# A change to a kernel

A Trainium2 kernel in raw Bass. Each change is traced through the code before it is run; then its result is given, and at the end why.

## The inputs

From the reference program:

~~~python
kernel_name = 'mk_xattn_ffn_d2_seqx_r8_a9e6c0'
~~~

The reference program's inputs, by name, type and shape:

~~~text
x: float32 [32, 128, 128]
ctx_1024: float32 [32, 120, 128]
mask_BxS2_bk0: bool [32, 120]
mask_1x1xSxS2_ik0: int32 [1, 1, 128, 120]
L0_xattn_ln_x_w: float32 [128]
L0_xattn_ln_x_b: float32 [128]
L0_xattn_ln_l_w: float32 [128]
L0_xattn_ln_l_b: float32 [128]
L0_xattn_Wq: float32 [128, 512]
L0_xattn_Wkv: float32 [128, 1024]
L0_xattn_q_scale: float32 [64]
L0_xattn_k_scale: float32 [64]
L0_xattn_Wo: float32 [512, 128]
L0_xattn_ln_o_w: float32 [128]
L0_xattn_ln_o_b: float32 [128]
L0_ffn_Wm: float32 [1536, 128]
L0_ffn_Wp: float32 [128, 1536]
L0_ffn_Wc1: float32 [32, 128]
L0_ffn_Wc2: float32 [1536, 32]
L1_xattn_w_q: float32 [128, 128]
L1_xattn_w_k: float32 [128, 128]
L1_xattn_w_v: float32 [128, 128]
L1_xattn_w_o: float32 [128, 128]
L1_ffn_g1: float32 [128]
L1_ffn_Wq: float32 [128, 128]
L1_ffn_Wdkv: float32 [128, 64]
L1_ffn_Wuk: float32 [64, 128]
L1_ffn_Wuv: float32 [64, 128]
L1_ffn_Wo: float32 [128, 128]
L1_ffn_g2: float32 [128]
L1_ffn_gate_w: float32 [128, 8]
L1_ffn_w1: float32 [8, 128, 256]
L1_ffn_w2: float32 [8, 256, 128]
~~~

## The kernel

This version passes the check below. Parts that the changes do not touch are left out, as marked.

~~~python
from contextlib import ExitStack, contextmanager
import concourse.bass as bass
from concourse import mybir
ALU = mybir.AluOpType
ACT = mybir.ActivationFunctionType
AX = mybir.AxisListType
F32 = mybir.dt.float32
BF16 = mybir.dt.bfloat16
I32 = mybir.dt.int32
U32 = mybir.dt.uint32
U8 = mybir.dt.uint8
P = 128
B = 32
D = 128
# ... lines 15 to 17 left out
LN_EPS = 1e-5
RMS_EPS = 1e-6
LAT = 64
# ... lines 21 to 24 left out
FIRST = 4
def wait(eng, sem, value):
    if isinstance(value, int) and value <= 0:
        return
    eng.wait_ge(sem, value)
# ... lines 30 to 32 left out
    def sem(name):
        given.append(nc.alloc_semaphore(f"{phase}_{name}"))
        return given[-1]
# ... lines 36 to 43 left out
        def sb(name, shape, dt=F32, stack=ctx):
            return stack.enter_context(nc.sbuf_tensor(name, shape, dt))
        X = sb("X", [P, B, D])
        X2 = sb("X2", [P, B, D])
        X3 = sb("X3", [P, B, D])
        stats6 = sb("stats6", [P, B, 6])
        mean = sb("mean", [P, B])
        rstd = sb("rstd", [P, B])
        rms = sb("rms", [P, B])
        mhalf = sb("mhalf", [P, B])
        small = sb("small", [P, 4, B])
        ident = sb("ident", [P, P])
        ident_bf = sb("ident_bf", [P, P], BF16)
        ones = sb("ones", [P, P])
        cols = sb("cols", [P, 8])
        LNX_W, LNX_B, LNL_W, LNL_B, QS, KS, G1, G2 = (cols[:, i:i + 1] for i in range(8))
# ... lines 60 to 71 left out
        psum = ctx.enter_context(nc.psum_tensor("psum", [P, 8, 512], F32))
# ... lines 73 to 96 left out
def inverse_roots(pool, out, of, mhalf, some):
    return pool.tensor_tensor(out[:, some], of[:, some], mhalf[0:of.shape[0], some], ALU.pow)
def softmax_units(nc, st, new_sem, psum, H, K, pt_plan, score, bank4_free, bank5_free, ident, tag):
    def sem(name):
        return [new_sem(f"{name}{u}") for u in range(2)]
    def sb(name, shape, dt=F32):
        return st.enter_context(nc.sbuf_tensor(f"{tag}_{name}", shape, dt))
    HB = H // 2
    n_max = [sb(f"n_max{u}", [P, H]) for u in range(2)]
    sums = [sb(f"sums{u}", [P, H]) for u in range(2)]
    r_sums = [sb(f"r_sums{u}", [P, H]) for u in range(2)]
    probs = [sb(f"probs{u}", [P, H, K]) for u in range(2)]
    probsT = [sb(f"probsT{u}", [P, 2, 4, P]) for u in range(2)]
    scored = sem("scored")
# ... lines 111 to 115 left out
    pt0_copied = sem("pt0_copied")
    pt1_copied = sem("pt1_copied")
    pv_done = sem("pv_done")
# ... lines 119 to 163 left out
def run_entries(eng, body, before_loop=None):
    body(0, 0, first=True)
    if before_loop:
        before_loop()
    with eng.Fori(0, B // 2 - 2) as i:
        body(2 * i + 1, 1)
        body(2 * i + 2, 0)
    body(B - 3, 1)
    body(B - 2, 0, after=False)
    body(B - 1, 1, after=False, next_=False)
def l0_attention(nc, psum, X, stats6, mean, rstd, mhalf, small, ident, ident_bf, ones, cols,
                 later_weights, x_in, cols_in, ctx_in, keep_in, lnow_in, lnob_in, wq_in, wkv_in, wo_in):
    H, HD = 8, 64
    K = C + P
# ... lines 178 to 180 left out
        def sb(name, shape, dt=F32):
            return st.enter_context(nc.sbuf_tensor(name, shape, dt))
        sem = sems.enter_context(signals(nc, "l0"))
# ... lines 184 to 190 left out
        wq = sb("wq", [D, INNER])
        wkv = sb("wkv", [D, 2 * INNER])
        wo = sb("wo", [P, 4, D])
# ... lines 194 to 201 left out
        c_loaded = [sem(f"c_loaded{g}") for g in range(NG)]
# ... lines 203 to 213 left out
        var_ready = sem("var_ready")
        scales_made = sem("scales_made")
# ... lines 216 to 306 left out
        cell = {}
# ... lines 308 to 326 left out
        pt_plan = ([(j, 0, C) for j in range(4)], [(j, C, P) for j in range(4)])
        r_wide = [sb(f"r_wide{u}", [P, 4, HD]) for u in range(2)]
        r_spread = sb("r_spread", [P, 2, P])
        outT = sb("outT", [P, 4, P])
        sum_repeated = [sem(f"sum_repeated{u}") for u in range(2)]
        r_turned = [sem(f"r_turned{u}") for u in range(2)]
        r_copied = [sem(f"r_copied{u}") for u in range(2)]
        out_scaled = [sem(f"out_scaled{u}") for u in range(2)]
        projected = sem("projected")
        projection_taken = sem("projection_taken")
        def bank4_free(pe, n, u):
            wait(pe, r_copied[1 - u], n if u == 0 else n + 1)
        def bank5_free(pe, n, u):
            if u == 0:
                wait(pe, projection_taken, n)
            else:
                wait(pe, out_scaled[0], n + 1)
        t = softmax_units(nc, st, sem, psum, 4, K, pt_plan, score, bank4_free, bank5_free, ident, "l0")
        pv_done, probsT = t["pv_done"], t["probsT"]
        def invert_sums(dve, n, u):
            t["dve_invert"](dve, n, u)
            wait(dve, r_turned[u], n)
            dve.tensor_copy(r_wide[u][:, :, :], t["r_sums"][u][:, :].unsqueeze(2).broadcast_to([P, 4, HD])).then_inc(sum_repeated[u], 1)
        def turn_sums(pe, n, u):
            wait(pe, sum_repeated[u], n + 1)
            wait(pe, t["pt0_copied"][u], n + 1)
            for b in range(2):
                tr = pe.transpose(psum[:, 4, b * P:(b + 1) * P],
                                  r_wide[u][:, 2 * b:2 * b + 2, :].rearrange("p h w -> p (h w)"), ident[:, :])
            tr.then_inc(r_turned[u], 1)
        def copy_sums(act, n, u):
            wait(act, r_turned[u], n + 1)
            wait(act, out_scaled[1 - u], n if u == 0 else n + 1)
            act.copy(r_spread[:, :, :], psum[:, 4, 0:2 * P].rearrange("p (b q) -> p b q", b=2)).then_inc(r_copied[u], 1)
# ... lines 361 to 371 left out
        def scale_out(dve, n, u):
            wait(dve, pv_done[u], n + 1)
            wait(dve, r_copied[u], n + 1)
            if u == 0:
                wait(dve, projected, n)
            dve.tensor_tensor(outT[:, 2 * u:2 * u + 2, :], psum[:, 5, 0:256].rearrange("p (b q) -> p b q", b=2),
                              r_spread[:, :, :], ALU.mult).then_inc(out_scaled[u], 1)
        def project(pe, n):
            wait(pe, out_scaled[1], n + 1)
            for c in range(4):
                mm = pe.matmul(psum[:, 5, 0:D], outT[:, c, :], wo[:, c, :], start=(c == 0), stop=(c == 3))
            mm.then_inc(projected, 1)
# ... lines 384 to 421 left out
                def scores(n, u, par, banks=(0, 1)):
                    cell["par"] = par
                    for bank in banks:
                        t["pe_scores"](pe, n, u, bank)
# ... lines 426 to 646 left out
                    pool.tensor_tensor(xs, xs, y_wb[:, :], ALU.add).then_inc(s["x_added"], 1)
                def body(n, par, first=False, next_=True, after=True):
                    if not first:
                        finish(n - 1)
                        add(n - 1)
                    if after:
                        norm_qk(n + 2)
# ... lines 654 to 665 left out
def l0_ffn(nc, psum, X, X2, XN, stats6, mean, rstd, mhalf, small, ident, ones, weights):
    with ExitStack() as sems, ExitStack() as st:
        def sb(name, shape, dt=F32):
            return st.enter_context(nc.sbuf_tensor(name, shape, dt))
# ... lines 670 to 672 left out
        earlier = sb("earlier", [P, P])
# ... lines 674 to 677 left out
            zn=sb("zn", [P, GB, D]), zT=sb("zT", [D, GB * P]), hT=[sb(f"hT{i}", [P, GB * P]) for i in range(4)],
            yT=sb("yT", [D, GB * P]), pool4=sb("pool4", [D, GB]))
        with signals(nc, "ffn") as sem:
            var_ready, router_consts = sem("var_ready"), sem("router_consts")
# ... lines 682 to 731 left out
def entries(n, count=1):
    return slice(n, n + count) if isinstance(n, int) else bass.ds(n, count)
# ... lines 734 to 743 left out
    zn, zT, hT, yT, pool4 = (bufs[k] for k in ("zn", "zT", "hT", "yT", "pool4"))
    ring = 3
    with ExitStack() as sems, ExitStack() as st:
        sem = sems.enter_context(signals(nc, f"ffn_step{step}"))
# ... lines 748 to 752 left out
        multiplied = [sem(f"multiplied{f}") for f in range(chunks)]
# ... lines 754 to 758 left out
        x_added = sem("ffn_x_added")
        x_stats = sem("ffn_x_stats")
        all_scales = sem("all_scales")
        rstd = scales[0] if scales else None
# ... lines 763 to 880 left out
            def body(g, first=False, final=False):
                for k, f in enumerate(range(1, chunks, 2) if maskT is None else range(chunks)):
                    activate(g, f)
                    if k == 0 and not final:
                        load_in(g + 1)
                if not first:
                    write_out(g - 1)
                pool_out(g)
# ... lines 889 to 897 left out
def wait_apart(eng, sem, value, met):
    eng.wait_ge(met, 1)
    wait(eng, sem, value)
def route(nc, psum, pooledT, wc1, wc2, same_entry, earlier, history, maskT, done, ident, ones, flag, step):
    with ExitStack() as sems, ExitStack() as st:
        def sb(name, shape, dt=F32):
            return st.enter_context(nc.sbuf_tensor(f"{name}_{step}", shape, dt))
        sem = sems.enter_context(signals(nc, f"route{step}"))
# ... lines 906 to 942 left out
        def _(pe):
            with where_not_done(pe, flag):
                pe.matmul(psum[0:32, 0, 0:B], wc1[:, :], pooledT[:, :], start=True, stop=True).then_inc(z_done, 1)
                pe.wait_ge(z_taken, 1)
                for q in range(4):
                    mm = pe.matmul(psum[32 * q:32 * q + 32, 1, 0:Q4], zr[:, :], wc2[:, q * Q4:(q + 1) * Q4], start=True, stop=True)
# ... lines 949 to 971 left out
        def _(dve):
            at = [0]
# ... lines 974 to 977 left out
            with where_not_done(dve, flag):
# ... lines 979 to 981 left out
                dve.tensor_scalar(hit[:, :], logits[:, :], 0.0, None, ALU.is_ge, ALU.add, accum_out=count[:, 0:1]).then_inc(counted, 1)
# ... lines 983 to 1008 left out
                with dve.Fori(0, DIGITS // UNROLL) as i:
# ... lines 1010 to 1014 left out
                at[0] += DIGITS * per_digit
                then(dve.memset(bits[:, 0:1], 1))
                count_trials(at[0], 1, DIGITS)
                at[0] += 3
                then(dve.memset(digit[:, :], 0.0))
                then(dve.tensor_tensor(threshold[:, :], found[:, :].bitcast(F32), sign[:, :], ALU.mult))
                then(dve.tensor_scalar(equal[:, :], logits[:, :], threshold[:, :], None, ALU.is_equal, ALU.add, accum_out=count[:, 1:2]))
                dve.tensor_scalar(hit[:, :], logits[:, :], threshold[:, :], None, ALU.is_gt, ALU.add,
                                  accum_out=count[:, 0:1]).then_inc(counted, 1)
                dve.wait_ge(totalled, DIGITS + 3)
                dve.tensor_scalar(need[:, :], total, -1.0, float(F_ITER), ALU.mult, ALU.add)
                then(dve.tensor_copy(offset[:, :], psum[:, 3, 0:1]))
                then(dve.memset(u[:, :], 1.0))
                then(dve.tensor_tensor_scan(rank[:, :], u[:, :], equal[:, :], offset[:, :], ALU.mult, ALU.add))
                then(dve.scalar_tensor_tensor(equal[:, :], rank[:, :], need[:, :], equal[:, :], ALU.is_le, ALU.mult))
                then(dve.tensor_tensor(chosen[:, :], hit[:, :], equal[:, :], ALU.add))
                then(dve.tensor_tensor(combined[:, :], history[:, :], chosen[:, :], ALU.max))
                then(dve.tensor_tensor(hit[:, :], combined[:, :], history[:, :], ALU.subtract))
                then(dve.tensor_copy(history[:, :], combined[:, :]))
                dve.tensor_scalar(combined[:, :], hit[:, :], 1.0, None, ALU.mult, ALU.add, accum_out=count[:, 0:1]).then_inc(mask_ready, 1)
                dve.wait_ge(mask_turned, 1)
                dve.tensor_copy(maskT[:, :, :], psum[:, 5, 0:3 * P].rearrange("p (j c) -> p j c", j=3))
# ... lines 1037 to 1042 stand in the diff
    H, HD = 16, 8
    K = C if l1 else P
    G1 = cols[:, 6:7]
    with ExitStack() as sems, ExitStack() as st:
        def sb(name, shape, dt=F32):
            return st.enter_context(nc.sbuf_tensor(f"{kind}_{name}", shape, dt))
        sem = sems.enter_context(signals(nc, kind))
        wq, wk, wv, wo = (weights[k] for k in ("wq", "wk", "wv", "wo"))
# ... lines 1051 to 1071 stand in the diff
                    pool.memset(bias[:, :], 0.0).then_inc(made, 1)
                pool.memset(own_rows[:, :], 1.0).then_inc(made, 1)
                n = 1 if l1 else 2
                pool.wait_ge(made, n)
                if not l1:
                    pool.affine_select(out=bias[:, :], in_=bias[:, :], compare_op=ALU.is_ge, fill=-1e9, base=0,
                                       pattern=[[-1, K]], channel_multiplier=1)
                pool.affine_select(out=own_rows[:, :], in_=own_rows[:, :], compare_op=ALU.is_ge, fill=0.0, base=0,
# ... lines 1080 to 1086 stand in the diff
                    inverse_roots(pool, scale, small[:, 1, :], mhalf, slice(0, FIRST))
        zn = sb("zn16", [P, D])
# ... lines 1089 to 1346 stand in the diff
                    for tile, src in moe_weights:
                        sp.dma_start(tile[...], src).then_inc(moe_weights_loaded, 16)
                    sp.wait_ge(moe_weights_loaded, 16 * len(moe_weights))
            else:
# ... lines 1351 to 1357 stand in the diff
                    with sp.Fori(0, B // 2 - 1) as i:
                        load(2 * i + 2, 0)
                        load(2 * i + 3, 1)
def moe(nc, psum, X2, X3, stats6, mean, rms, mhalf, small, ident, cols, weights, out):
    NE, HID, HALVES = 8, 256, 2
    G2 = cols[:, 7:8]
    N = GB * P
    with ExitStack() as sems, ExitStack() as st:
        def sb(name, shape, dt=F32):
            return st.enter_context(nc.sbuf_tensor(name, shape, dt))
        sem = sems.enter_context(signals(nc, "moe"))
        w1, w2, gate = (weights[k] for k in ("w1", "w2", "gate"))
        index = sb("index", [P, NE])
        step, var_ready, iota_made = sem("moments_step"), sem("var_ready"), sem("iota_made")
        index_i = sb("index_i", [P, NE], I32)
        with nc.Block() as block:
            @block.vector
            def _(dve):
                moments(dve, stats6, mean, small, step)
                dve.tensor_tensor(small[:, 0, :], mean[:, :], mean[:, :], ALU.mult).then_inc(var_ready, 1)
                dve.wait_ge(var_ready, 1)
                dve.tensor_tensor(small[:, 1, :], small[:, 0, :], small[:, 3, :], ALU.add).then_inc(var_ready, 1)
                dve.wait_ge(var_ready, 2)
                dve.tensor_scalar(small[:, 2, :], small[:, 1, :], RMS_EPS, None, ALU.add).then_inc(var_ready, 1)
# ... lines 1382 to 1384 left out
            def _(pool):
                pool.iota(index_i[:, :], pattern=[[1, NE]], base=0, channel_multiplier=0).then_inc(iota_made, 1)
                pool.wait_ge(var_ready, 3)
                inverse_roots(pool, rms, small[:, 2, :], mhalf, slice(0, GB))
# ... lines 1389 to 1400 left out
        RING = 4
# ... lines 1402 to 1417 left out
        with nc.Block() as block:
            @block.tensor
            def _(pe):
                def turn_input(g):
                    wait(pe, s["h_made"], g + 1)
                    wait(pe, s["h_copied"], g)
                    for b in range(GB):
                        tr = pe.transpose(psum[:, 0, b * P:(b + 1) * P], hn[:, b, :], ident[:, :])
                    tr.then_inc(s["h_turned"], 1)
                def ask_gate(g, par):
                    wait(pe, s["h_copied"], g + 1)
                    wait(pe, s["logits_copied"], g)
                    for b in range(GB):
                        mm = pe.matmul(psum[:, 1, b * NE:(b + 1) * NE], hT[par][:, b * P:(b + 1) * P], gate[:, :],
# ... lines 1432 to 1439 left out
                def down(g, e):
# ... lines 1441 to 1443 left out
                    for b in range(GB):
                        for half in range(HALVES):
                            i = 2 * e + half
                            mm = pe.matmul(psum[:, 5 + e % 2, b * D:(b + 1) * D], hid[i % RING][:, b * P:(b + 1) * P], w2[:, i, :],
                                           start=(half == 0), stop=(half == HALVES - 1))
                    mm.then_inc(expert[e], 1)
                def body(g, par, final=False):
                    for i in range(NC_):
                        up(g, par, i)
                        if i % 2 == 1 and i >= 3:
                            down(g, (i - 3) // 2)
                        if i == 7 and not final:
                            turn_input(g + 1)
                        if i == 9 and not final:
                            ask_gate(g + 1, 1 - par)
                    down(g, NE - 1)
# ... lines 1460 to 1593 left out
    T = lambda n: f(np.asarray(i[n]).T)
# ... lines 1595 to 1620 left out
~~~

## The check

Each version is built for the chip and then run in the instruction-level simulator with its race detector on. The run must end, and the outputs must be finite and agree with the reference within bounds. A version can fail by a data race, a semaphore race, a deadlock, NaN or inf, wrong values, a read of memory that it has not written, or a refusal by the build. The simulator fills memory that was never written with NaN and refuses most reads of bytes that still belong to an earlier tile.

## Change 1, to the kernel above

~~~diff
--- before.py
+++ after.py
@@ -1037,6 +1037,16 @@
                 then(dve.tensor_scalar(novelty[:, :], psum[:, 6, 0:1], 1.0 / (B * F_ITER), None, ALU.mult))
                 then(dve.tensor_scalar(little[:, :], novelty[:, :], 0.7, None, ALU.is_lt))
                 then(dve.tensor_copy(done[:, :], little[:, :]))
+def run_steps(eng, body):
+    for n in range(-2, 4):
+        body(n, n % 2)
+    with eng.Fori(0, B // 2 - 4) as i:
+        body(2 * i + 4, 0)
+        body(2 * i + 5, 1)
+    for n in range(B - 4, B + 2):
+        body(n, n % 2)
+def there(n):
+    return not isinstance(n, int) or 0 <= n < B
 def attention16(nc, kind, psum, XI, XO, stats6, mean, rstd, mhalf, small, ident, ident_bf, ones, cols,
                 weights, ctxT_in, moe_weights):
     l1 = kind == "l1"
@@ -1051,21 +1061,33 @@
         wdkv = None if l1 else weights["wdkv"]
         bias = sb("bias", [P, K], BF16)
         own_rows = sb("own_rows", [P, H])
+        own_slots = sb("own_slots", [P, 4])
         scale = sb("scale", [P, B])
+        V = [sb(f"V{i}", [P, 4 * (P + HD)]) for i in range(2)]
+        ONE = sb("ONE", [P, 4 * (32 + HD)])
         step = sem("moments_step")
         var_ready = sem("var_ready")
-        all_scales = sem("all_scales")
+        one_zeroed = sem("one_zeroed")
+        rows_made = sem("rows_made")
         made = sem("made")
         with nc.Block() as block:
             @block.vector
             def _(dve):
+                dve.memset(ONE[:, :], 0.0).then_inc(one_zeroed, 1)
                 moments(dve, stats6, mean, small, step)
                 dve.tensor_scalar(small[:, 0, :], small[:, 3, :], LN_EPS, None, ALU.add).then_inc(var_ready, 1)
                 if l1:
                     dve.tensor_scalar(bias[:, :], weights["mask"][:, :], 0.0, -2e9, ALU.is_equal, ALU.mult)
-                    return
-                dve.tensor_scalar(small[:, 1, :], small[:, 3, :], 1.0 + RMS_EPS, RMS_EPS * LN_EPS, ALU.mult,
-                                  ALU.add).then_inc(var_ready, 1)
+                else:
+                    dve.tensor_scalar(small[:, 1, :], small[:, 3, :], 1.0 + RMS_EPS, RMS_EPS * LN_EPS, ALU.mult,
+                                      ALU.add).then_inc(var_ready, 1)
+                dve.wait_ge(one_zeroed, 1)
+                for slot in range(4):
+                    dve.memset(ONE[:, slot * (32 + HD):slot * (32 + HD) + HD], 1.0)
+                for q in range(2):
+                    dve.memset(V[q][:, :], 0.0)
+                dve.wait_ge(rows_made, 1)
+                dve.tensor_reduce(own_slots[:, :], own_rows[:, :].rearrange("p (t s) -> p s t", t=4), AX.X, ALU.add)
             @block.gpsimd
             def _(pool):
                 if not l1:
@@ -1080,7 +1102,7 @@
                                    pattern=[[-HD, H]], channel_multiplier=1).then_inc(made, 1)
                 pool.wait_ge(made, n + 1)
                 pool.affine_select(out=own_rows[:, :], in_=own_rows[:, :], compare_op=ALU.is_ge, fill=0.0, base=HD - 1,
-                                   pattern=[[HD, H]], channel_multiplier=-1)
+                                   pattern=[[HD, H]], channel_multiplier=-1).then_inc(rows_made, 1)
                 pool.wait_ge(var_ready, 1 if l1 else 2)
                 inverse_roots(pool, rstd, small[:, 0, :], mhalf, slice(0, FIRST))
                 if not l1:
@@ -1089,258 +1111,308 @@
         zT = sb("zT16", [D, P])
         cT = [sb(f"cT{i}", [D, C]) for i in range(2)]
         latT = sb("latT", [LAT, P])
-        kT = sb("kT", [P, K])
-        QT = [sb(f"QT{i}", [P, P]) for i in range(2)]
-        KX = [sb(f"KX{i}", [P, H, K]) for i in range(2)]
-        V = [sb(f"V{i}", [P, 4 * (P + HD)]) for i in range(2)]
-        names = ("z_made z_turned z_copied q_proj q_copied lat_copied k_proj v_proj k_copied v_copied k_spread x_added x_stats "
-                 "v_zeroed").split()
-        s = {name: sem(name) for name in names}
+        qT = sb("qT", [P, P])
+        kT = [sb(f"kT{i}", [P, K]) for i in range(2)]
+        QX = [sb(f"QX{i}", [P, 4, P]) for i in range(2)]
+        n_max = [sb(f"n_max{i}", [P, H]) for i in range(2)]
+        probs = [sb(f"probs{i}", [P, H, K]) for i in range(2)]
+        probsT = sb("probsT", [P, 4, 4, P])
+        r_sums = sb("r_sums", [P, P])
+        outT = sb("outT", [P, P])
+        z_made = sem("z_made")
+        z_turned = sem("z_turned")
+        z_copied = sem("z_copied")
+        x_out_made = sem("x_out_made")
+        scales_made = sem("scales_made")
+        q_proj = sem("q_proj")
+        lat_copied = sem("lat_copied")
+        kv_proj = sem("kv_proj")
+        q_copied = sem("q_copied")
+        k_copied = sem("k_copied")
+        v_copied = sem("v_copied")
+        q_spread = sem("q_spread")
+        scored = sem("scored")
+        max_a_taken = sem("max_a_taken")
+        max_b_taken = sem("max_b_taken")
+        b_shifted = sem("b_shifted")
+        a_exp_done = sem("a_exp_done")
+        b_exp_done = sem("b_exp_done")
+        turned = [sem(f"turned{g}") for g in range(4)]
+        copied = [sem(f"copied{g}") for g in range(4)]
+        multiplied = [sem(f"multiplied{g}") for g in range(4)]
+        sums_inverted = sem("sums_inverted")
+        out_scaled = sem("out_scaled")
+        projected = sem("projected")
+        projection_added = sem("projection_added")
+        x_stats = sem("x_stats")
         c_loaded = [sem(f"c_loaded{i}") for i in range(2)]
         moe_weights_loaded = sem("moe_weights_loaded")
-        cell = {}
-        def score(pe, n, u, c):
-            par = cell["par"]
-            wait(pe, s["q_copied"], n + 1)
-            wait(pe, s["k_spread"], n + 1)
-            pe.matmul(psum[:, 2 * u + c, 0:4 * K], ident_bf[:, :], bias[:, :].unsqueeze(1).broadcast_to([P, 4, K]),
-                      start=True, stop=False, skip_group_check=True)
-            h = 8 * u + 4 * c
-            return pe.matmul(psum[:, 2 * u + c, 0:4 * K], QT[par][:, :], KX[par][:, h:h + 4, :].rearrange("p h k -> p (h k)"),
-                             start=False, stop=True, skip_group_check=True)
-        pt_plan = ([(j, 0, K) for j in range(4)], [(4 + j, 0, K) for j in range(4)])
-        r_wide = sb("r_wide", [P, 4, 4, HD])
-        r_spread = sb("r_spread", [P, P])
-        first_half = sb("first_half", [P, P])
-        both_halves = sb("both_halves", [P, P])
-        outT = sb("outT", [P, P])
-        sum_repeated = [sem(f"sum_repeated{u}") for u in range(2)]
-        r_turned = sem("r_turned")
-        r_copied = sem("r_copied")
-        half_taken = sem("half_taken")
-        halves_added = sem("halves_added")
-        out_scaled = sem("out_scaled")
-        projected = sem("projected")
-        projection_taken = sem("projection_taken")
-        def bank4_free(pe, n, u):
-            if u == 0:
-                wait(pe, r_copied, n)
-            else:
-                wait(pe, t["pt0_copied"][0], n + 1)
-        def bank5_free(pe, n, u):
-            if u == 0:
-                wait(pe, projection_taken, n)
-            else:
-                wait(pe, half_taken, n + 1)
-        t = softmax_units(nc, st, sem, psum, 8, K, pt_plan, score, bank4_free, bank5_free, ident, kind)
-        pv_done, probsT = t["pv_done"], t["probsT"]
-        def invert_sums(dve, n, u):
-            t["dve_invert"](dve, n, u)
-            wait(dve, r_turned, n)
-            by_tile = t["r_sums"][u][:, :].rearrange("p (s t) -> p t s", t=4).unsqueeze(3).broadcast_to([P, 4, 2, HD])
-            dve.tensor_copy(r_wide[:, :, 2 * u:2 * u + 2, :], by_tile).then_inc(sum_repeated[u], 1)
-        def turn_sums(pe, n):
-            for u in range(2):
-                wait(pe, sum_repeated[u], n + 1)
-            wait(pe, t["pt0_copied"][1], n + 1)
-            pe.transpose(psum[:, 4, 0:P], r_wide[:, :, :, :].rearrange("p t s d -> p (t s d)"), ident[:, :]).then_inc(r_turned, 1)
-        def copy_sums(dve, n):
-            wait(dve, r_turned, n + 1)
-            wait(dve, out_scaled, n)
-            dve.tensor_copy(r_spread[:, :], psum[:, 4, 0:P]).then_inc(r_copied, 1)
-        def multiply_v(pe, n, u, par):
-            wait(pe, t["pt0_copied"][u], n + 1)
-            wait(pe, t["pt1_copied"][u], n + 1)
-            for slot in (2 * u, 2 * u + 1):
-                for tile in range(4):
-                    mm = pe.matmul(psum[32 * tile:32 * tile + 32, 5, 0:P], V[par][0:K, slot * P + 32 * tile:slot * P + 32 * tile + 32],
-                                   probsT[u][0:K, slot - 2 * u, tile, :], start=(slot == 2 * u), stop=(slot == 2 * u + 1),
-                                   skip_group_check=True)
-            mm.then_inc(pv_done[u], 1)
-        def take_first_half(dve, n):
-            wait(dve, pv_done[0], n + 1)
-            wait(dve, halves_added, n)
-            dve.tensor_copy(first_half[:, :], psum[:, 5, 0:P]).then_inc(half_taken, 1)
-        def scale_out(dve, n):
-            wait(dve, pv_done[1], n + 1)
-            wait(dve, half_taken, n + 1)
-            wait(dve, out_scaled, n)
-            dve.tensor_tensor(both_halves[:, :], psum[:, 5, 0:P], first_half[:, :], ALU.add).then_inc(halves_added, 1)
-            wait(dve, halves_added, n + 1)
-            wait(dve, r_copied, n + 1)
-            wait(dve, projected, n)
-            dve.tensor_tensor(outT[:, :], both_halves[:, :], r_spread[:, :], ALU.mult).then_inc(out_scaled, 1)
-        def project(pe, n):
-            wait(pe, out_scaled, n + 1)
-            pe.matmul(psum[:, 5, 0:D], outT[:, :], wo[:, :], start=True, stop=True).then_inc(projected, 1)
+        def row(T, n):
+            return T[:, entries(n), :].rearrange("p a d -> p (a d)")
+        def copy_input(eng, m):
+            if there(m):
+                wait(eng, z_turned, m + 1)
+                wait(eng, q_proj, m)
+                if l1:
+                    eng.tensor_copy(zT[:, :], psum[:, 7, 0:P]).then_inc(z_copied, 1)
+                else:
+                    eng.activation(zT[:, :], psum[:, 7, 0:P], ACT.Copy, scale=G1).then_inc(z_copied, 1)
+        def copy_group(copy, eng, n, g):
+            if there(n):
+                wait(eng, turned[g], n + 1)
+                wait(eng, multiplied[g], n)
+                copy(probsT[0:K, g, :, :], psum[0:K, 4 + g % 2, :].rearrange("k (j q) -> k j q", j=4)).then_inc(copied[g], 1)
+        def copy_values(copy, eng, m, par):
+            if there(m):
+                wait(eng, kv_proj, m + 1)
+                wait(eng, multiplied[3], m - 1)
+                placed = V[par][0:K, :].rearrange("k (s c) -> k s c", s=4)[:, :, 0:P].rearrange("k s (t w) -> k s t w", w=32)
+                copy(placed[:, :, :, 0:HD],
+                     psum[0:K, 7, 3 * P:4 * P].rearrange("k (s t d) -> k s t d", s=4, d=HD)).then_inc(v_copied, 1)
         with nc.Block() as block:
             @block.tensor
             def _(pe):
                 def turn_input(m):
-                    wait(pe, s["z_made"], m + 1)
-                    wait(pe, s["k_copied"], m)
-                    pe.transpose(psum[:, 6, 0:P], zn[:, :], ident[:, :]).then_inc(s["z_turned"], 1)
+                    if there(m):
+                        wait(pe, z_made, m + 1)
+                        wait(pe, q_copied, m)
+                        wait(pe, k_copied, m)
+                        wait(pe, v_copied, m)
+                        pe.transpose(psum[:, 7, 0:P], zn[:, :], ident[:, :]).then_inc(z_turned, 1)
                 def project_q(m):
-                    wait(pe, s["z_copied"], m + 1)
-                    wait(pe, s["v_copied"], m)
-                    if not l1:
-                        pe.matmul(psum[0:LAT, 7, P:2 * P], wdkv[:, :], zT[:, :], start=True, stop=True)
-                    pe.matmul(psum[:, 7, 0:P], wq[:, :], zT[:, :], start=True, stop=True).then_inc(s["q_proj"], 1)
-                def project_k(m, par):
-                    if l1:
-                        wait(pe, c_loaded[par], m // 2 * 16 + 16)
-                        pe.matmul(psum[:, 6, 0:K], wk[:, :], cT[par][:, :], start=True, stop=True).then_inc(s["k_proj"], 1)
-                    else:
-                        wait(pe, s["lat_copied"], m + 1)
-                        pe.matmul(psum[:, 6, 0:K], wk[:, :], latT[:, :], start=True, stop=True).then_inc(s["k_proj"], 1)
-                def values(m, par):
-                    wait(pe, s["q_copied"], m + 1)
-                    pe.matmul(psum[0:K, 7, 0:P], cT[par][:, :] if l1 else latT[:, :], wv[:, :], start=True,
-                              stop=True).then_inc(s["v_proj"], 1)
-                def scores(n, u, par, banks=(0, 1)):
-                    cell["par"] = par
-                    for bank in banks:
-                        t["pe_scores"](pe, n, u, bank)
-                def body(n, par, first=False, next_=True, after=True):
-                    if after:
-                        turn_input(n + 2)
-                    if next_:
-                        values(n + 1, 1 - par)
-                    t["pe_turn_probs0"](pe, n, 0)
-                    if not first:
-                        project(pe, n - 1)
-                    if next_:
-                        scores(n + 1, 0, 1 - par, (0,))
-                    t["pe_turn_probs1"](pe, n, 0)
-                    if next_:
-                        scores(n + 1, 0, 1 - par, (1,))
-                    if after:
-                        project_q(n + 2)
-                    multiply_v(pe, n, 0, par)
-                    t["pe_turn_probs0"](pe, n, 1)
-                    if after:
-                        project_k(n + 2, par)
-                    if next_:
-                        scores(n + 1, 1, 1 - par, (0,))
-                    t["pe_turn_probs1"](pe, n, 1)
-                    if next_:
-                        scores(n + 1, 1, 1 - par, (1,))
-                    turn_sums(pe, n)
-                    multiply_v(pe, n, 1, par)
-                def prepare(m):
-                    turn_input(m)
-                    project_q(m)
-                    project_k(m, m)
-                prepare(0)
-                values(0, 0)
-                scores(0, 0, 0)
-                scores(0, 1, 0)
-                prepare(1)
-                wait(pe, s["k_copied"], 2)
-                run_entries(pe, body)
-                project(pe, B - 1)
+                    if there(m):
+                        wait(pe, z_copied, m + 1)
+                        if not l1:
+                            pe.matmul(psum[0:LAT, 7, 2 * P:3 * P], wdkv[:, :], zT[:, :], start=True, stop=True)
+                        pe.matmul(psum[:, 7, P:2 * P], wq[:, :], zT[:, :], start=True, stop=True).then_inc(q_proj, 1)
+                def project_kv(m, par):
+                    if there(m):
+                        if l1:
+                            wait(pe, c_loaded[par], (m - par) * 8 + 16)
+                            source = cT[par]
+                        else:
+                            wait(pe, lat_copied, m + 1)
+                            wait(pe, q_copied, m + 1)
+                            source = latT
+                        at = 2 * P if l1 else 0
+                        pe.matmul(psum[:, 7, at:at + K], wk[:, :], source[:, :], start=True, stop=True)
+                        pe.matmul(psum[0:K, 7, 3 * P:4 * P], source[:, :], wv[:, :], start=True, stop=True).then_inc(kv_proj, 1)
+                def scores(n, par):
+                    if there(n):
+                        wait(pe, q_spread, n + 1)
+                        wait(pe, k_copied, n + 1)
+                        wait(pe, a_exp_done, n)
+                        wait(pe, b_shifted, n)
+                        for t in range(4):
+                            pe.matmul(psum[:, t, 0:4 * K], ident_bf[:, :], bias[:, :].unsqueeze(1).broadcast_to([P, 4, K]),
+                                      start=True, stop=False, skip_group_check=True)
+                        for s in range(4):
+                            for t in range(4):
+                                mm = pe.matmul(psum[:, t, s * K:(s + 1) * K], QX[par][32 * t:32 * t + 32, s, :],
+                                               kT[par][32 * t:32 * t + 32, :], start=False, stop=(s == 3),
+                                               skip_group_check=True)
+                        mm.then_inc(scored, 1)
+                def turn_group(n, par, g):
+                    if there(n):
+                        wait(pe, a_exp_done if g < 2 else b_exp_done, n + 1)
+                        wait(pe, copied[(g + 2) % 4], n if g < 2 else n + 1)
+                        for j in range(4):
+                            tr = pe.transpose(psum[0:K, 4 + g % 2, j * P:(j + 1) * P], probs[par][:, 4 * g + j, :], ident[:, :])
+                        tr.then_inc(turned[g], 1)
+                def multiply_v(n, par, g):
+                    if there(n):
+                        wait(pe, copied[g], n + 1)
+                        if g == 0:
+                            wait(pe, v_copied, n + 1)
+                            wait(pe, projection_added, n)
+                        for tile in range(4):
+                            pe.matmul(psum[32 * tile:32 * tile + 32, 6, 0:P], V[par][0:K, g * P + 32 * tile:g * P + 32 * tile + 32],
+                                      probsT[0:K, g, tile, :], start=(g == 0), stop=(g == 3), skip_group_check=True)
+                        for tile in range(4):
+                            mm = pe.matmul(psum[32 * tile:32 * tile + 32, 6, P:2 * P], ONE[0:K, 32 * g:32 * g + 32],
+                                           probsT[0:K, g, tile, :], start=False, stop=(g == 3), skip_group_check=True)
+                        mm.then_inc(multiplied[g], 1)
+                def project(n):
+                    if there(n):
+                        wait(pe, out_scaled, n + 1)
+                        pe.matmul(psum[:, 6, 2 * P:3 * P], outT[:, :], wo[:, :], start=True, stop=True).then_inc(projected, 1)
+                def body_l1(n, par):
+                    multiply_v(n - 1, 1 - par, 0)
+                    multiply_v(n - 1, 1 - par, 1)
+                    turn_input(n + 1)
+                    project_q(n + 1)
+                    project_kv(n + 1, 1 - par)
+                    multiply_v(n - 1, 1 - par, 2)
+                    multiply_v(n - 1, 1 - par, 3)
+                    turn_group(n, par, 0)
+                    turn_group(n, par, 1)
+                    project(n - 1)
+                    scores(n + 1, 1 - par)
+                    turn_group(n, par, 2)
+                    turn_group(n, par, 3)
+                def body_mla(n, par):
+                    turn_input(n + 1)
+                    turn_group(n - 1, 1 - par, 3)
+                    turn_group(n - 1, 1 - par, 2)
+                    project_q(n + 1)
+                    for g in range(4):
+                        multiply_v(n - 1, 1 - par, g)
+                    turn_group(n, par, 0)
+                    project_kv(n + 1, 1 - par)
+                    turn_group(n, par, 1)
+                    scores(n + 1, 1 - par)
+                    project(n - 1)
+                run_steps(pe, body_l1 if l1 else body_mla)
             @block.scalar
             def _(act):
-                def copy_input(m):
-                    wait(act, s["z_turned"], m + 1)
-                    wait(act, s["q_proj"], m)
-                    act.activation(zT[:, :], psum[:, 6, 0:P], ACT.Copy, scale=1.0 if l1 else G1).then_inc(s["z_copied"], 1)
-                def copy_q(m, par):
-                    wait(act, s["q_proj"], m + 1)
-                    if not l1:
-                        wait(act, s["v_proj"], m)
-                        act.copy(latT[:, :], psum[0:LAT, 7, P:2 * P]).then_inc(s["lat_copied"], 1)
-                    wait(act, t["scored"][1], m - 1)
-                    act.mul(QT[par][:, :], psum[:, 7, 0:P], float(HD) ** -0.5).then_inc(s["q_copied"], 1)
-                def copy_k(m):
-                    wait(act, s["k_proj"], m + 1)
-                    wait(act, s["k_spread"], m)
-                    act.copy(kT[:, :], psum[:, 6, 0:K]).then_inc(s["k_copied"], 1)
-                def copy_values(m, par):
-                    wait(act, s["v_proj"], m + 1)
-                    wait(act, t["pv_done"][1], m - 1)
-                    placed = V[par][0:K, :].rearrange("k (s c) -> k s c", s=4)[:, :, 0:P].rearrange("k s (t w) -> k s t w", w=32)
-                    act.copy(placed[:, :, :, 0:HD], psum[0:K, 7, 0:P].rearrange("k (s t d) -> k s t d", s=4, d=HD)).then_inc(s["v_copied"], 1)
-                def body(n, par, first=False, next_=True, after=True):
-                    if after:
-                        copy_input(n + 2)
-                    if next_:
-                        copy_values(n + 1, 1 - par)
-                    t["act_copy_pt0"](act, n, 0)
-                    t["act_exp"](act, n, 1)
-                    if after:
-                        copy_q(n + 2, par)
-                    if after:
-                        copy_k(n + 2)
-                    t["act_copy_pt0"](act, n, 1)
-                    if next_:
-                        t["act_exp"](act, n + 1, 0)
-                def prepare(m):
-                    copy_input(m)
-                    copy_q(m, m)
-                    copy_k(m)
-                wait(act, s["v_zeroed"], 2)
-                prepare(0)
-                copy_values(0, 0)
-                t["act_exp"](act, 0, 0)
-                prepare(1)
-                run_entries(act, body)
+                def copy_q(m):
+                    if there(m):
+                        wait(act, q_proj, m + 1)
+                        wait(act, q_spread, m)
+                        act.mul(qT[:, :], psum[:, 7, P:2 * P], float(HD) ** -0.5).then_inc(q_copied, 1)
+                def copy_latent(m):
+                    if there(m):
+                        wait(act, q_proj, m + 1)
+                        wait(act, kv_proj, m)
+                        act.copy(latT[:, :], psum[0:LAT, 7, 2 * P:3 * P]).then_inc(lat_copied, 1)
+                def copy_k(m, par):
+                    if there(m):
+                        wait(act, kv_proj, m + 1)
+                        wait(act, scored, m - 1)
+                        at = 2 * P if l1 else 0
+                        act.copy(kT[par][:, :], psum[:, 7, at:at + K]).then_inc(k_copied, 1)
+                def exp_a(n, par):
+                    if there(n):
+                        wait(act, max_a_taken, n + 1)
+                        wait(act, turned[1], n - 1)
+                        for h in range(8):
+                            e = act.activation(probs[par][:, h, :], psum[:, h // 4, (h % 4) * K:(h % 4 + 1) * K], ACT.Exp,
+                                               bias=n_max[par][:, h:h + 1])
+                        e.then_inc(a_exp_done, 1)
+                def exp_b(n, par):
+                    if there(n):
+                        wait(act, b_shifted, n + 1)
+                        act.activation(probs[par][:, 8:16, :], probs[par][:, 8:16, :], ACT.Exp).then_inc(b_exp_done, 1)
+                def body_l1(n, par):
+                    exp_a(n, par)
+                    copy_q(n + 1)
+                    copy_k(n + 1, 1 - par)
+                    exp_b(n, par)
+                    copy_group(act.copy, act, n, 0)
+                    copy_group(act.copy, act, n, 3)
+                def body_mla(n, par):
+                    copy_values(act.copy, act, n, par)
+                    exp_b(n - 1, 1 - par)
+                    copy_input(act, n + 1)
+                    exp_a(n, par)
+                    copy_q(n + 1)
+                    copy_latent(n + 1)
+                    copy_k(n + 1, 1 - par)
+                    copy_group(act.copy, act, n, 0)
+                run_steps(act, body_l1 if l1 else body_mla)
             @block.vector
             def _(dve):
-                def norm_input(m):
-                    src = XI[:, entries(m), :].rearrange("p a d -> p (a d)")
-                    wait(dve, s["z_turned"], m)
-                    dve.tensor_scalar(zn[:, :], src, mean[:, entries(m)], (rstd if l1 else scale)[:, entries(m)], ALU.subtract,
-                                      ALU.mult).then_inc(s["z_made"], 1)
-                    if not l1:
-                        dve.tensor_scalar(XO[:, entries(m), :].rearrange("p a d -> p (a d)"), src, mean[:, entries(m)],
-                                          rstd[:, entries(m)], ALU.subtract, ALU.mult)
+                def max_a(n, par):
+                    if there(n):
+                        wait(dve, scored, n + 1)
+                        dve.tensor_reduce(n_max[par][:, 0:8].rearrange("p (c j) -> p c j", c=2),
+                                          psum[:, 0:2, 0:4 * K].rearrange("p c (j k) -> p c j k", k=K), AX.X, ALU.max,
+                                          negate=True).then_inc(max_a_taken, 1)
+                def max_b(n, par):
+                    if there(n):
+                        wait(dve, scored, n + 1)
+                        dve.tensor_reduce(n_max[par][:, 8:16].rearrange("p (c j) -> p c j", c=2),
+                                          psum[:, 2:4, 0:4 * K].rearrange("p c (j k) -> p c j k", k=K), AX.X, ALU.max,
+                                          negate=True).then_inc(max_b_taken, 1)
+                def shift_b(n, par):
+                    if there(n):
+                        wait(dve, max_b_taken, n + 1)
+                        wait(dve, turned[3], n - 1)
+                        wait(dve, turned[2], n - 1)
+                        dve.tensor_tensor(probs[par][:, 8:16, :].rearrange("p (c j) k -> p c j k", c=2),
+                                          psum[:, 2:4, 0:4 * K].rearrange("p c (j k) -> p c j k", k=K),
+                                          n_max[par][:, 8:16].rearrange("p (c j) -> p c j", c=2).unsqueeze(3).broadcast_to([P, 2, 4, K]),
+                                          ALU.add).then_inc(b_shifted, 1)
+                def invert_sums(n):
+                    if there(n):
+                        wait(dve, multiplied[3], n + 1)
+                        wait(dve, out_scaled, n)
+                        dve.reciprocal(r_sums[:, :], psum[:, 6, P:2 * P]).then_inc(sums_inverted, 1)
+                def scale_out(n):
+                    if there(n):
+                        wait(dve, sums_inverted, n + 1)
+                        wait(dve, projected, n)
+                        dve.tensor_tensor(outT[:, :], psum[:, 6, 0:P], r_sums[:, :], ALU.mult).then_inc(out_scaled, 1)
                 def add_projection(n):
-                    wait(dve, projected, n + 1)
-                    xs = XO[:, entries(n), :].rearrange("p a d -> p (a d)")
-                    dve.tensor_tensor(xs, psum[:, 5, 0:D], xs, ALU.add).then_inc(projection_taken, 1)
-                    wait_apart(dve, projection_taken, n + 1, s["z_made"])
-                    dve.bn_stats(stats6[:, entries(n), :].rearrange("p a d -> p (a d)"), xs).then_inc(s["x_stats"], 1)
-                def body(n, par, first=False, next_=True, after=True):
-                    if after:
-                        norm_input(n + 2)
-                    if not first:
-                        copy_sums(dve, n - 1)
-                        scale_out(dve, n - 1)
-                    t["dve_max"](dve, n, 1)
-                    if not first:
-                        add_projection(n - 1)
-                    invert_sums(dve, n, 0)
-                    t["dve_copy_pt1"](dve, n, 0)
-                    take_first_half(dve, n)
-                    if next_:
-                        t["dve_max"](dve, n + 1, 0)
-                    invert_sums(dve, n, 1)
-                    t["dve_copy_pt1"](dve, n, 1)
-                for q in range(2):
-                    dve.memset(V[q][:, :], 0.0).then_inc(s["v_zeroed"], 1)
-                norm_input(0)
-                t["dve_max"](dve, 0, 0)
-                norm_input(1)
-                run_entries(dve, body, before_loop=lambda: wait(dve, all_scales, 1 if l1 else 2))
-                copy_sums(dve, B - 1)
-                scale_out(dve, B - 1)
-                add_projection(B - 1)
+                    if there(n):
+                        wait(dve, projected, n + 1)
+                        if not l1:
+                            wait(dve, x_out_made, n + 1)
+                        dve.tensor_tensor(row(XO, n), psum[:, 6, 2 * P:3 * P], row(XO, n), ALU.add).then_inc(projection_added, 1)
+                def take_stats(n):
+                    if there(n):
+                        wait(dve, projection_added, n + 1)
+                        dve.bn_stats(row(stats6, n), row(XO, n)).then_inc(x_stats, 1)
+                def body_l1(n, par):
+                    copy_input(dve, n + 1)
+                    copy_group(dve.tensor_copy, dve, n - 1, 2)
+                    shift_b(n, par)
+                    invert_sums(n - 1)
+                    scale_out(n - 1)
+                    copy_group(dve.tensor_copy, dve, n, 1)
+                    add_projection(n - 1)
+                    take_stats(n - 2)
+                    copy_values(dve.tensor_copy, dve, n + 1, 1 - par)
+                    max_a(n + 1, 1 - par)
+                    max_b(n + 1, 1 - par)
+                def body_mla(n, par):
+                    max_a(n, par)
+                    add_projection(n - 2)
+                    copy_group(dve.tensor_copy, dve, n - 1, 3)
+                    copy_group(dve.tensor_copy, dve, n - 1, 2)
+                    max_b(n, par)
+                    shift_b(n, par)
+                    invert_sums(n - 1)
+                    scale_out(n - 1)
+                    copy_group(dve.tensor_copy, dve, n, 1)
+                    take_stats(n - 2)
+                run_steps(dve, body_l1 if l1 else body_mla)
+                dve.wait_ge(x_stats, B)
             @block.gpsimd
             def _(pool):
-                def spread_k(m, par):
-                    wait(pool, s["k_copied"], m + 1)
-                    wait(pool, t["scored"][1], m - 1)
-                    pool.tensor_tensor(KX[par][:, :, :], kT[:, :].unsqueeze(1).broadcast_to([P, H, K]),
-                                       own_rows[:, :].unsqueeze(2).broadcast_to([P, H, K]), ALU.mult).then_inc(s["k_spread"], 1)
-                spread_k(0, 0)
-                if not l1:
-                    inverse_roots(pool, scale, small[:, 1, :], mhalf, slice(FIRST, B)).then_inc(all_scales, 1)
-                spread_k(1, 1)
-                inverse_roots(pool, rstd, small[:, 0, :], mhalf, slice(FIRST, B)).then_inc(all_scales, 1)
-                with pool.Fori(0, B // 2 - 1) as i:
-                    spread_k(2 * i + 2, 0)
-                    spread_k(2 * i + 3, 1)
+                def norm_input(m):
+                    if there(m):
+                        wait(pool, z_turned, m)
+                        pool.tensor_scalar(zn[:, :], row(XI, m), mean[:, entries(m)], (rstd if l1 else scale)[:, entries(m)],
+                                           ALU.subtract, ALU.mult).then_inc(z_made, 1)
+                def norm_output(m):
+                    if there(m):
+                        pool.tensor_scalar(row(XO, m), row(XI, m), mean[:, entries(m)], rstd[:, entries(m)],
+                                           ALU.subtract, ALU.mult).then_inc(x_out_made, 1)
+                def spread_q(m, par):
+                    if there(m):
+                        wait(pool, q_copied, m + 1)
+                        wait(pool, scored, m - 1)
+                        pool.tensor_tensor(QX[par][:, :, :], qT[:, :].unsqueeze(1).broadcast_to([P, 4, P]),
+                                           own_slots[:, :].unsqueeze(2).broadcast_to([P, 4, P]), ALU.mult).then_inc(q_spread, 1)
+                def later_scales(n):
+                    if isinstance(n, int) and -2 <= n < 2:
+                        some = slice(FIRST + 7 * (n + 2), FIRST + 7 * (n + 3))
+                        inverse_roots(pool, rstd, small[:, 0, :], mhalf, some).then_inc(scales_made, 1)
+                        if not l1:
+                            inverse_roots(pool, scale, small[:, 1, :], mhalf, some).then_inc(scales_made, 1)
+                    if isinstance(n, int) and n == 2:
+                        pool.wait_ge(scales_made, 4 if l1 else 8)
+                def body_l1(n, par):
+                    norm_input(n + 1)
+                    spread_q(n + 1, 1 - par)
+                    later_scales(n)
+                def body_mla(n, par):
+                    norm_output(n)
+                    norm_input(n + 2)
+                    spread_q(n + 1, 1 - par)
+                    later_scales(n)
+                run_steps(pool, body_l1 if l1 else body_mla)
             if not l1:
                 @block.sync
                 def _(sp):
@@ -1351,7 +1423,7 @@
                 @block.sync
                 def _(sp):
                     def load(m, par):
-                        wait(sp, s["v_proj"], m - 1)
+                        wait(sp, kv_proj, m - 1)
                         sp.dma_start(cT[par][:, :], ctxT_in[entries(m)].rearrange("a d t -> (a d) t")).then_inc(c_loaded[par], 16)
                     load(0, 0)
                     load(1, 1)
~~~

### Trace

1. Hunks in order.
 - Hunk 1 adds `run_steps` (n = -2..3 unrolled, a loop over 4..27, n = 28..33 unrolled) and `there(n)`.
 - Hunk 2 adds `own_slots`, `ONE`, early `V` and the semaphores `one_zeroed` and `rows_made`; DVE now fills `V` and `ONE` in the setup block.
 - Hunk 3 adds `.then_inc(rows_made, 1)` on Pool.
 - Hunk 4 replaces the attention body. Scores use banks 0-3, transposes banks 4-5, PV, sums and projection bank 6, and input, q, latent, k and v bank 7. It adds new semaphores, `QX` in place of `KX`, sums through `ONE`, and normalisation on Pool.
 - Hunk 5 changes the context load's wait to `kv_proj`.

2. Loop coverage. The `Fori` has 32/2-4 = 12 trips, so n = 4..27. Symbolic indices reach from n-2 = 2 to n+2 = 29, all inside 0..31. The last static step, n = 33, reaches `add_projection(31)` (MLA) and `take_stats(31)` (both kinds), so `x_stats` ends at 32 and `wait_ge(x_stats, B)` is met. Parity `n % 2` gives 0 for -2 and 1 for -1, matching the loop's 0 and 1.

3. Setup block. `ONE` is zeroed, then `dve.wait_ge(one_zeroed, 1)` precedes the ones. `own_slots` is reduced after `dve.wait_ge(rows_made, 1)`, and Pool's path to `rows_made` needs nothing from DVE's end. The block ends before any reader. Closed.

4. Does the head layout agree? Partition p belongs to head p//8 = 4t+s, with t = p//32. `own_slots[p, s]` sums `own_rows` over t, so `QX[32t:32t+32, s]` keeps only head 4t+s. It lands in bank t, columns s*K, and `psum[:, h // 4, (h % 4) * K...]` reads it as h. Row tiles 0, 32, 64 and 96 write distinct banks, as the Trainium skill's PSUM page requires of different row tiles. The v columns `(s t d)` are head 4s+t, and `multiply_v` pairs slot g, tile with `probsT[g, tile]`, head 4g+tile. The layout agrees.

5. Does `ONE[0:K, 32*g:32*g+32]` hit the right rows? Ones lie at 40g..40g+8, offset 8g within the slice: 0, 8, 16, 24. V's slot starts at 136g against slice 128g, also offset 8g. Numerators and sums share rows 32*tile+8g+d.

6. Written bits in bank 6. The sum matmuls have `start=False` even at g = 0. The four V matmuls at g = 0 have `start=True`, each clearing its quadrant of the whole bank, so the first sum matmul overwrites and later ones accumulate. `project` clears again only after `out_scaled`. Bank 6 is also kept apart between engines: `wait(pe, projection_added, n)` precedes the next entry's first write, although its columns 0:2P do not overlap the 2P:3P that DVE reads.

7. Later scales. Slices are 4:11, 11:18, 18:25, 25:32. In MLA, step 2 issues `norm_input(4)` before `pool.wait_ge(scales_made, 8)`. Is `scale[:, 4]` ready? That call waits `z_turned` 4, which follows `z_made` 4, the completion of `norm_input(3)` at step 1. Each Q7 core finishes its share in order and completion needs all eight, so the roots of step -2 are done. Step 3 comes after the explicit wait. In l1, column 4 is first read at step 3. Closed.

8. MLA progress. Step -1: `turn_input(0)`, z_copied 1, q_proj 1, q/lat_copied 1, kv_proj 1, k_copied 1, q_spread 1, scored 1. Step 0: ACT first makes v_copied 1, which `turn_input(1)` needs; `max_a(0)` lets `exp_a(0)` run, then `turn_group(0,0,0)`. Step 1: `exp_b(0)` precedes groups 3 and 2, DVE copies both, and multiplied[3] = 1 lets DVE invert. Step 2: `add_projection(0)` precedes DVE's wait for multiplied[3], and gives the `projection_added` 1 that `multiply_v(1, ., 0)` needs. Step 4 repeats this, and the tail only drops calls. No cycle.

9. l1 progress. Step -1: DVE `copy_input(0)`, PE q and kv, ACT `copy_q(0)`, `copy_k(0)`, Pool spread, scored 1, DVE maxima. Step 0: groups 2 and 3 wait for b_exp_done 1 and copied[0], copied[1] = 1, all issued without needing them. Step 1: DVE `copy_input(2)` precedes `copy_group(0,2)`, matching PE. No cycle.

10. Reuse of buffers. probs: `turned[1]`, `turned[2]` and `turned[3]` at n-1. kT and QX: `scored` m-1. qT: `q_spread` m. latT: `kv_proj` m. V: `multiplied[3]` m-1. outT: `projected` n. cT: `kv_proj` m-1, with c_loaded values 16, 32, ... per parity. Banks 0-3 are rewritten after `a_exp_done` and `b_shifted`; banks 4-5 after `copied[(g + 2) % 4]`. Closed.

11. Bank 7 in MLA. `turn_input(m)` waits q, k and v copied m. `project_q` waits z_copied m+1. `project_kv` waits `lat_copied` and `wait(pe, q_copied, m + 1)`. All bank 7 reads are on ACT. Every PE write is separated from every reader.

12. Bank 7 in l1. After `project_q(m)` increments `q_proj`, ACT runs `act.mul(qT[:, :], psum[:, 7, P:2 * P], ...)`. PE goes on to `project_kv(m, par)`, whose l1 branch has only `wait(pe, c_loaded[par], (m - par) * 8 + 16)`. It then writes `psum[:, 7, 2P:2P+K]` and `psum[0:K, 7, 3P:4P]`. Does anything order this after `copy_q(m)`? The earlier `turn_input(m)` waited only q_copied m, the previous entry. `z_copied` m+1 comes from DVE before `q_proj`. `c_loaded` comes from a load issued two entries earlier, except for the first two, preloaded. The first PE wait on the new q copy, through `q_spread`, is in `scores`, after both writes. Nothing closes it.

13. Do they meet? At m = 2 the context is loaded well ahead, so PE issues both matmuls directly behind `project_q`, while ACT starts its 128-column read on the same `q_proj`. Columns differ, but bank and quadrants are the same. The Trainium skill's PSUM page says a TensorE write and a ScalarE access to one bank and quadrant collide even on disjoint columns. The passing code had the l1 k projection in bank 6 while q was in bank 7, and `values` waited `q_copied`, so this pair is new.

14. A second pair in l1: after `kv_proj`, ACT's `copy_k` and DVE's `copy_values` both read bank 7, and neither waits for the other. The same page counts reads against reads as collisions. It is met later than the pair in step 12.

15. Operands. Pool touches only SBUF. `shift_b` and `scale_out` have at most one PSUM tensor input each. K's 128-column slots in MLA fit one 512-word bank. `KX`, `r_wide` and the half buffers leave while a larger `probs` and `QX` come, so there is no growth.

16. Weighing. Numerics, counts and progress close. The unclosed place is l1's bank 7, where the PE k/v projection is unordered against ACT's q copy on every entry, followed by the two readers of the k/v output. The forecast is a data race in the form of a PSUM bank conflict. The doubt is whether the check judges by bank or only by bytes, since no bytes overlap.

Verdict before the run: it fails with a data race (chance of passing: 40 in 100).

### Result

The version failed with a data race.

~~~text
PsumBankConflict: PSUM bank conflict (core 0): Activation READ(psum) and the earlier PE WRITE(psum) both use PSUM bank 7, partitions 0-31, and nothing orders them: the earlier instruction is PE instruction #2432 and engine Activation is only synchronized with PE instructions through #2430.
Prior Instruction I-4254 :  PE Matmult out=[dt.float32@psum_set+3968:[[4096, 120], [1, 128]]] in=[dt.float32@l1_wv_set:[[128, 128], [1, 128]], dt.float32@l1_cT0_set:[[120, 128], [1, 120]]] start_tensor_calc=True stop_tensor_calc=True tile_size=(128, 128) tile_position=(0, 0)  update:S[l1_kv_proj]++1
Current Instruction I-5250 : ACT Activation wait:S[l1_q_proj]>=1 out=[dt.float32@l1_qT_set:[[128, 128], [1, 128]]] in=[dt.float32@psum_set+3712:[[4096, 128], [1, 128]], 0, 0.3535533905932738, 0] func=ActivationFunctionType.Identity  update:S[l1_q_copied]++1
~~~

## Trying a fix

Step 12 found it: `l1_wv` is the v matmul of `project_kv`, and the Activation waiting on `l1_q_proj` is `copy_q`, both in bank 7. The l1 branch needs its own `q_copied` wait. Step 14's unordered readers are mended by making `copy_values` wait for `k_copied`.

~~~diff
--- before.py
+++ after.py
@@ -1167,4 +1167,6 @@
                 wait(eng, kv_proj, m + 1)
                 wait(eng, multiplied[3], m - 1)
+                if l1:
+                    wait(eng, k_copied, m + 1)
                 placed = V[par][0:K, :].rearrange("k (s c) -> k s c", s=4)[:, :, 0:P].rearrange("k s (t w) -> k s t w", w=32)
                 copy(placed[:, :, :, 0:HD],
@@ -1190,4 +1192,5 @@
                         if l1:
                             wait(pe, c_loaded[par], (m - par) * 8 + 16)
+                            wait(pe, q_copied, m + 1)
                             source = cT[par]
                         else:
~~~

In l1 both k/v matmuls now follow `copy_q(m)`, and the DVE value copy follows ACT's `copy_k(m)`; `turn_input` already waits for all three copies. The new risk is a cycle. `copy_q(n + 1)` needs only `exp_a(n)`, whose maxima belong to step n-1, and `copy_k` needs nothing that follows `copy_values(n + 1)` on DVE. Counts stay one per entry. What remains is a fault elsewhere that the first report hid. Chance of passing: 86 in 100.

The patched version passed the check.

The run confirms that both added waits build, end and pass together; neither was tested alone, and the patched version was not run on a chip. The patch cures the fault. It gives up the overlap of the l1 k/v matmuls with `copy_q`, and of the two readers. The same wait could stand above `if l1:` in `project_kv`. "needs only `exp_a(n)`" is false: `copy_q` also waits for `q_proj` and `q_spread`.

## Why change 1 failed

What decides is the rule on the Trainium skill's PSUM page: two engines are kept apart by bank and 32-partition quadrant, whichever columns they use. Before the change the k projection used bank 6, `values` waited for `q_copied`, and ACT made both the k and the v copies.

On a chip the result would be at risk if the accesses overlapped: the page measures `PSUM_COLLISION` and mostly wrong data for colliding reads, even at disjoint columns. That overlap was not run.

The trace in hindsight. The forecast was right. Steps 12 and 13 decided it, and they hold. The message shows the pair already at m = 0, the first entry, where step 13 illustrated it with m = 2. It also settles step 16's doubt whether the check judges by bank or by bytes: by bank and partitions. Step 14's second pair, ACT `copy_k` with DVE `copy_values`, is real by the code but no message shows it; the patched version orders it through `k_copied`.

To carry over. When a change gathers several PSUM regions into one bank, check that any two accesses by different engines that share a 32-partition quadrant of it are ordered, reads against reads included and even at disjoint columns, and look in each variant's branch for a wait that the other branch has.
